# A change to a kernel

A Trainium2 kernel in raw Bass. Each change is traced through the code before it is run; then its result is given, and at the end why.

## The inputs

From the reference program:

~~~python
kernel_name = 'mk_audio_tower_d1_tok_audfeat512_r4_2a58a2'
~~~

The reference program's inputs, by name, type and shape:

~~~text
x: float32 [128, 750, 32]
L0_tok_W: float32 [512, 128]
L0_tok_b: float32 [128]
L0_attn_Wq: float32 [8, 128, 64]
L0_attn_Wk: float32 [8, 128, 64]
L0_attn_Wv: float32 [8, 128, 128]
L0_attn_Wlt: float32 [1024, 128]
L0_ffn_Wr: float32 [128, 8]
L0_ffn_br: float32 [8]
L0_ffn_W1: float32 [8, 128, 512]
L0_ffn_b1: float32 [8, 512]
L0_ffn_W2: float32 [8, 512, 128]
L0_ffn_b2: float32 [8, 128]
~~~

## The kernel

This version passes the check below. Parts that the changes do not touch are left out, as marked.

~~~python
from contextlib import ExitStack
import concourse.bass as bass
from concourse import mybir
ALU = mybir.AluOpType
ACT = mybir.ActivationFunctionType
F32 = mybir.dt.float32
F32R = mybir.dt.float32r
I32 = mybir.dt.int32
AX_X = mybir.AxisListType.X
P = 128
B, L, FEAT = 128, 750, 32
PATCH, STRIDE = 16, 8
S = (L - PATCH) // STRIDE + 1
D = 128
H, E = 8, 64
NE, FF = 8, 512
FC = FF // P
EPS = 1e-5
T = B * S
ROW = STRIDE * FEAT
NROW = S + 1
KC = ROW // P
GB = 4
NG = B // GB
GT = GB * S
HH = H // 2
UN = 2 * GB
LAG_S, LAG_T, LAG_TK, LAG_M, LAG_V = 1, 2, 3, 4, 8
CT = 512
NCH = T // CT
RT = CT // P
NT = T // P
TURNS = 4
LAG_P = 2
AC = H * D // P
ROWW = D + 4
TT = 512
TR = TT // P
ROOM = T + TT
# ... lines 40 to 46 stand in the diff
SETUP = 9
assert 2 * T % TT == 0 and T % CT == 0 and GT <= 512 and HH * S == GT and H * S * D == S * H * D
def at_least(eng, sem, value):
    if isinstance(value, int) and value <= 0:
        return
    eng.wait_ge(sem, value)
# ... lines 53 to 57 left out
def exists(g):
    return not isinstance(g, int) or 0 <= g < NG
def build(nc, x, tok_w, tok_b, wq, wk, wv, wlt, wr, br, w1, b1, w2, b2, out):
# ... lines 61 to 66 stand in the diff
    with ExitStack() as ctx, nc.allow_non_contiguous_dma("biases once"):
        def sb(name, shape, dt=F32, stack=ctx):
            return stack.enter_context(nc.sbuf_tensor(name, shape, dt))
        def sem(name):
            return ctx.enter_context(nc.semaphore(name))
        ident = sb("ident", [P, P])
        center = sb("center", [P, P])
        average = sb("average", [P, P])
        ones = sb("ones", [P, P])
        before = sb("before", [P, P])
        wlt_h = sb("wlt_h", [P, AC, D], F32R)
        wlt_l = sb("wlt_l", [P, AC, D], F32R)
        w1_h = sb("w1_h", [D, NE * FF], F32R)
        w1_l = sb("w1_l", [D, NE * FF], F32R)
        loading = ExitStack()
        w2room = sb("w2room", [P, NE, WB], stack=loading)
        loading.close()
# ... lines 84 to 94 left out
        hch0 = sb("hch0", [D, CT])
        first = ExitStack()
        tokw = sb("tokw", [P, 2 * KC, D], stack=first)
# ... lines 98 to 111 left out
        xnT = sb("xnT", [D, 2, GT], stack=first)
        xn_h = sb("xn_h", [D, GT], F32R, stack=first)
        xn_l = sb("xn_l", [D, GT], F32R, stack=first)
        xtok_h = sb("xtok_h", [S, 2, GB, D], F32R, stack=first)
        xtok_l = sb("xtok_l", [S, 2, GB, D], F32R, stack=first)
        z = sb("z", [D, 2, GB, H, S], stack=first)
        peak = sb("peak", [S, 2, HH], stack=first)
        cent = sb("cent", [S, 2, HH, S], stack=first)
        expo = sb("expo", [S, 2, HH, S], stack=first)
        total = sb("total", [S, 2, HH], stack=first)
        inv = sb("inv", [S, 2, HH], stack=first)
        prob = sb("prob", [S, 2, HH, S], stack=first)
        probT_h = sb("probT_h", [S, 2, HH, S], F32R, stack=first)
        probT_l = sb("probT_l", [S, 2, HH, S], F32R, stack=first)
# ... lines 126 to 128 left out
        val = sb("val", [D, 2, GB, HH, S], stack=first)
        w1last_a = w2room[:].rearrange("p e n -> p (e n)")[:, 2 * H * GT:2 * H * GT + NE // 2 * FF]
# ... lines 131 to 136 stand in the diff
        second = ExitStack()
        arow = [arow0, sb("arow1", [P, RT, H * D], stack=second)]
        hch = [hch0, sb("hch1", [D, CT], stack=second)]
        aT_h = sb("aT_h", [P, TURNS, CT], F32R, stack=second)
        aT_l = sb("aT_l", [P, TURNS, CT], F32R, stack=second)
        h1 = sb("h1", [D, 2, CT], stack=second)
        sqB = sb("sqB", [D, CT], stack=second)
        hcB = sb("hcB", [D, CT], stack=second)
        varB = sb("varB", [P, RT], stack=second)
        rstdB = sb("rstdB", [P, 2, RT], stack=second)
        lg = sb("lg", [P, RT, NE], stack=second)
        eq = sb("eq", [P, RT, NE], stack=second)
        key = sb("key", [P, RT, NE], stack=second)
        one1 = sb("one1", [P, RT, NE], stack=second)
        one2 = sb("one2", [P, RT, NE], stack=second)
        mask = sb("mask", [P, RT, NE], F32R, stack=second)
        place = sb("place", [P, RT, NE], stack=second)
        top = sb("top", [P, 8, RT], stack=second)
        base = sb("base", [P, NE], stack=second)
        posf = sb("posf", [P, 2, RT], stack=second)
# ... lines 157 to 163 stand in the diff
        starts = sb("starts", [P, 1], stack=second)
        holds = sb("holds", [P, NE], stack=second)
        jump = sb("jump", [P, NE], stack=second)
        tile_no = sb("tile_no", [TILES, 1], stack=second)
        past = sb("past", [TILES, NE], stack=second)
        jumps = sb("jumps", [TILES, NE], stack=second)
        ahead = sb("ahead", [TILES, 1], stack=second)
        entry = sb("entry", [TILES, 2], stack=second)
        second.close()
        third = ExitStack()
        tin = sb("tin", [P, XRING, TR, ROWW], stack=third)
# ... lines 175 to 177 left out
        x_h = sb("x_h", [D, 2, TT], F32R, stack=third)
        x_l = sb("x_l", [D, 2, TT], F32R, stack=third)
        hid_h = sb("hid_h", [P, FC, TT], F32R, stack=third)
        hid_l = sb("hid_l", [P, FC, TT], F32R, stack=third)
# ... lines 182 to 187 stand in the diff
        count_ps, hc_ps = bank[5], bank[6]
        var_ps = count_ps[:, 192:192 + RT]
        cum_ps, ntile_ps, row_ps = res_ps[:, 0:NE], res_ps[:, 64:64 + NE], hc_ps[0:1, 0:2 * TILES]
        xt_ps, hid_ps, y_ps, yt_ps = bank[0], bank[1:5], bank[5:7], bank[7]
        ws_small, ws_tok, ws_qk, ws_v, ws_lt, ws_1, ws_2 = (sem(n) for n in (
            "ws_small", "ws_tok", "ws_qk", "ws_v", "ws_lt", "ws_1", "ws_2"))
        cs = sem("cs")
        qkT_done, qkT_kept, pair_done, pair_kept = (sem(n) for n in ("qkT_done", "qkT_kept", "pair_done", "pair_kept"))
        split_v, split_lt, high_kept, low_kept, split_c = (sem(n) for n in (
            "split_v", "split_lt", "high_kept", "low_kept", "split_c"))
        ws_b1, ws_last, w1_based, ws_b2 = (sem(n) for n in ("ws_b1", "ws_last", "w1_based", "ws_b2"))
        x_in = [sem("x_in0"), sem("x_in1")]
        xT_done, xT_kept, h_done, h_kept, h_out = (sem(n) for n in ("xT_done", "xT_kept", "h_done", "h_kept", "h_out"))
        hc_done, sq_kept, hcs_kept, var_done, var_kept, rstd_kept, diag_kept, spread_done = (sem(n) for n in (
            "hc_done", "sq_kept", "hcs_kept", "var_done", "var_kept", "rstd_kept", "diag_kept", "spread_done"))
        xnT_kept, xnh_kept, xnl_kept, xn_done, xtokh_kept, xtokl_kept = (sem(n) for n in (
            "xnT_kept", "xnh_kept", "xnl_kept", "xn_done", "xtokh_kept", "xtokl_kept"))
        z_done, z_kept = sem("z_done"), sem("z_kept")
        score_done, peak_kept, cent_kept, exp_kept, total_kept, inv_kept = (sem(n) for n in (
            "score_done", "peak_kept", "cent_kept", "exp_kept", "total_kept", "inv_kept"))
        prob_kept, probT_done, probTh_kept, probTl_kept = (sem(n) for n in (
            "prob_kept", "probT_done", "probTh_kept", "probTl_kept"))
        mix_done, mixh_kept, mixl_kept, val_done, val_kept = (sem(n) for n in (
            "mix_done", "mixh_kept", "mixl_kept", "val_done", "val_kept"))
        val_out = [sem("val_out0"), sem("val_out1")]
        a_in = [sem("a_in0"), sem("a_in1")]
        aT_done, aTh_kept, aTl_kept, proj_done, h1_kept = (sem(n) for n in (
            "aT_done", "aTh_kept", "aTl_kept", "proj_done", "h1_kept"))
        hc2_done, sq2_kept, hcs2_kept, var2_done, var2_kept, rstd2_kept = (sem(n) for n in (
            "hc2_done", "sq2_kept", "hcs2_kept", "var2_done", "var2_kept", "rstd2_kept"))
        lg_done, route, mask_kept, gap_kept, gapexp_kept, count_done, posi_kept = (sem(n) for n in (
            "lg_done", "route", "mask_kept", "gap_kept", "gapexp_kept", "count_done", "posi_kept"))
        tok_done, trow_kept, res_done, res_kept, goal_kept = (sem(n) for n in (
            "tok_done", "trow_kept", "res_done", "res_kept", "goal_kept"))
# ... lines 222 to 234 stand in the diff
        block = ctx.enter_context(nc.Block())
        mm = nc.tensor.matmul
        def three(dst, wh, wl, vh, vl, start, stop):
            mm(dst, wh, vh, start=start, stop=False)
            mm(dst, wh, vl, start=False, stop=False)
            return mm(dst, wl, vh, start=False, stop=stop)
# ... lines 241 to 262 left out
        def blocks(eng, total, size, step):
            for n in range(size):
                step(n, 0, n)
            with eng.Fori(1, total // size) as i:
                for q in range(size):
                    step(size * i + q, i, q)
            for n in range(total // size * size, total):
                step(n, n // size, n % size)
        def tiles(eng, step):
            for n in range(XRING):
                step(n, 0, n)
            with eng.Fori(1, (TILES - 2) // XRING) as i:
                for q in range(XRING):
                    step(XRING * i + q, i, q)
            for n in range((TILES - 2) // XRING * XRING, TILES + 1):
                step(n, n // XRING, n % XRING)
        def is_tile(n):
            return not isinstance(n, int) or 0 <= n < TILES
# ... lines 281 to 284 left out
        def lay_pads(eng, experts):
            eng.wait_ge(padi_kept, 1)
            for e in experts:
                row = eng.value_load(padi[0:1, e:e + 1], min_val=e * ROOM, max_val=e * ROOM + T)
                eng.dma_start(sorted_dram[bass.ds(row, TT), :].rearrange("(p r) w -> p r w", p=P),
                              blank[:]).then_inc(pads_in, 16)
        def first_part_computed(eng):
            eng.wait_ge(h_out, 16 * NG)
            eng.wait_ge(val_kept, H * NG)
        def first_part_over(eng):
            eng.wait_ge(h_out, 16 * NG)
            for half in (0, 1):
                eng.wait_ge(val_out[half], 16 * NG)
        @block.sync
        def _(sp):
            def load_x(g, i, q):
                at_least(sp, xT_done, KC * (g - 1))
                if isinstance(g, int):
                    src = x_rows[g * GB:(g + 1) * GB, 0:NROW * ROW]
                else:
                    src = x_rows[bass.ds(g * GB, GB), 0:NROW * ROW]
                sp.dma_start(xin[:, q], src.rearrange("b (r c) -> r b c", c=ROW)).then_inc(x_in[q], 16)
            def store_h(g):
                at_least(sp, h_kept, g + 1)
                dst = h_dram[:, g * GT:(g + 1) * GT] if isinstance(g, int) else h_dram[:, bass.ds(g * GT, GT)]
                sp.dma_start(dst, hT[:]).then_inc(h_out, 16)
            def load_a(c, i, q):
                at_least(sp, aT_done, AC * (c - 1))
                at_least(sp, h1_kept, c - 1)
                if isinstance(c, int):
# ... lines 315 to 321 stand in the diff
            sp.dma_start(wv_raw, wv.rearrange("h d f -> d h f")).then_inc(ws_v, 16)
            load_x(1, 0, 1)
            store_h(0)
            def step(g, k, i, q):
# ... lines 326 to 330 left out
                if isinstance(g, int) and g == NG - 1 and k == 0:
                    sp.wait_ge(low_kept, NE)
                    for half in (0, 1):
                        sp.wait_ge(val_out[half], 16 * (CT // GT + 1))
                    load_a(0, 0, 0)
                gv, h = back(g, k, LAG_V)
                if h % HH == HH - 1 and exists(gv):
                    half = h // HH
                    at_least(sp, val_kept, H * gv + h + 1)
                    dst = ax_in[gv * GB:(gv + 1) * GB] if isinstance(gv, int) else ax_in[bass.ds(gv * GB, GB)]
                    sp.dma_start(dst[:, :, half * HH:(half + 1) * HH, :].rearrange("b f h i -> f b (h i)"),
                                 val[:, half].rearrange("f b h i -> f b (h i)")).then_inc(val_out[half], 16)
            steps_first(sp, step)
# ... lines 344 to 357 stand in the diff
                at_least(sp, hid_done, FC * (n - 1))
                for half, src in ((0, w1_h), (1, w1_l)):
                    sp.dma_start(w1t[:, q % 2, half].bitcast(F32),
                                 src[:, bass.ds(e * FF, FF)].bitcast(F32)).then_inc(w1_in[q % 2], 16)
            def load_w2(n, q):
                e = sp.value_load(whosei[0:1, bass.ds(n, 1)], min_val=0, max_val=NE - 1)
                at_least(sp, part_done, FC * (n - 1))
                sp.dma_start(w2t[:, q % 2].bitcast(F32), w2s[:].rearrange("p e n -> p (e n)")[:, bass.ds(e * WB, WB)].bitcast(F32)
# ... lines 366 to 374 stand in the diff
            sp.wait_ge(h1_kept, NCH)
            sp.wait_ge(low_kept, 2 * NE)
            sp.wait_ge(ws_b2, 16)
            lay_pads(sp, range(0, NE, 2))
            sp.wait_ge(table, 1)
# ... lines 380 to 402 stand in the diff
            def const(ins):
                count[0] += 1
# ... lines 405 to 407 left out
            const(pool.memset(average[:], 1.0 / D))
# ... lines 409 to 413 left out
            const(pool.affine_select(out=ident[:], in_=ident[:], compare_op=ALU.not_equal, fill=1.0, base=0,
                                     pattern=[[-1, P]], channel_multiplier=1))
            const(pool.affine_select(out=center[:], in_=center[:], compare_op=ALU.not_equal, fill=1.0 - 1.0 / D,
                                     base=0, pattern=[[-1, P]], channel_multiplier=1))
            const(pool.affine_select(out=before[:], in_=before[:], compare_op=ALU.is_gt, fill=0.0, base=0,
                                     pattern=[[1, P]], channel_multiplier=-1))
# ... lines 420 to 425 left out
            def scale_prob(g, k):
# ... lines 427 to 430 left out
                nc.gpsimd.tensor_tensor(prob[:, k % 2], expo[:, k % 2],
                                        inv[:, k % 2].unsqueeze(2).to_broadcast([S, HH, S]), ALU.mult).then_inc(prob_kept, 1)
            def root(g):
                at_least(pool, var_kept, g + 1)
                at_least(pool, diag_kept, g)
                nc.gpsimd.tensor_tensor(rstdA[:], varA[:], power[0:S, :], ALU.pow).then_inc(rstd_kept, 1)
# ... lines 437 to 442 left out
            def step(g, k, i, q):
# ... lines 444 to 459 left out
                if isinstance(g, int) and g == 1:
# ... lines 461 to 463 left out
                    at = slice(k * FF, (k + 1) * FF)
# ... lines 465 to 475 left out
            def lay(ins):
                laid[0] += 1
                ins.then_inc(goal_kept, 1)
                pool.wait_ge(goal_kept, laid[0])
            lay(pool.iota(base[:], pattern=[[ROOM, NE]], base=0, channel_multiplier=0,
# ... lines 481 to 487 stand in the diff
            lay(pool.iota(tile_no[:], pattern=[[0, 1]], base=0, channel_multiplier=1,
                          allow_small_or_imprecise_dtypes=True))
# ... lines 490 to 500 stand in the diff
                at_least(pool, mask_kept, c - 1)
                nc.gpsimd.tensor_tensor(rstdB[:, q], varB[:], power[:], ALU.pow).then_inc(rstd2_kept, 1)
            def set_goals(c, q):
                pool_waits((scattered[q], 16 * 2 * RT * (c // 2) if isinstance(c, int) else 8 * 2 * RT * (c - q)))
                nc.gpsimd.tensor_copy(trow[:, q, :, :, D:D + 1].bitcast(I32), goal[:].unsqueeze(3)).then_inc(goal_kept, 1)
                pool_waits((goal_kept, LAID + 2 * c + 1))
                nc.gpsimd.tensor_scalar(goal[:], goal[:], float(CT), None, ALU.add).then_inc(goal_kept, 1)
            def scatter(c, q, choice):
                if choice == 0:
                    pool_waits((goal_kept, LAID + 2 * c + 2), (trow_kept, c + 1), (posi_kept, c + 1))
                for r in range(RT):
                    pool.indirect_dma_start(
                        out=sorted_dram, out_offset=bass.IndirectOffsetOnAxis(ap=posi[:, q, choice, r:r + 1], axis=0),
                        in_=trow[:, q, choice, r], in_offset=None).then_inc(scattered[q], 16)
            def chunk(c, i, q, more):
                after_first = not isinstance(c, int) or c > 0
                root2(c, q)
                if after_first:
                    for choice in (0, 1):
                        scatter(c - 1, 1 - q, choice)
                set_goals(c, q)
                if isinstance(c, int) and c in (1, 2):
                    for e in range(4 * c - 4, 4 * c):
                        low_w(w2raw[:, e, :, 1], w2split[:, e, :, 0], w2split[:, e, :, 1], NE + e)
# ... lines 525 to 545 stand in the diff
            act.dma_start(tokb[:], tok_b.rearrange("(d o) -> d o", o=1)).then_inc(ws_small, 16)
            act.dma_start(raw[:, 0:H * E], wq.rearrange("h d e -> d h e")).then_inc(ws_qk, 16)
# ... lines 548 to 552 left out
            def keep_xT(g, c):
                at_least(act, xT_done, KC * g + c + 1)
                at_least(act, h_done, g)
                A(xT[:, c], front_ps[c][:, 0:GB * NROW].rearrange("p (b r) -> p b r", b=GB), ACT.Copy).then_inc(xT_kept, 1)
            def keep_h(g):
# ... lines 558 to 560 left out
                A(hT[:], front_ps[0][:, 0:GT], ACT.Identity, bias=tokb[:]).then_inc(h_kept, 1)
            def keep_sq(g):
                at_least(act, hc_done, g + 1)
                at_least(act, var_done, g)
                A(sqA[:], front_ps[1][:, 0:GT], ACT.Square).then_inc(sq_kept, 1)
            def keep_hc(g):
                at_least(act, xnT_kept, g)
                A(hcA[:], front_ps[1][:, 0:GT], ACT.Copy).then_inc(hcs_kept, 1)
            def keep_xnh(g, q):
# ... lines 570 to 572 left out
                A(xn_h[:], xnT[:, q], ACT.Copy).then_inc(xnh_kept, 1)
            def keep_xtokh(g, q):
                at_least(act, xn_done, g + 1)
                at_least(act, mix_done, UN * (g - 1))
                A(xtok_h[:, q], front_ps[1][0:S, :].rearrange("t (b d) -> t b d", b=GB), ACT.Copy).then_inc(xtokh_kept, 1)
            def keep_z(g, h, q):
                at_least(act, z_done, H * g + h + 1)
                at_least(act, score_done, UN * (g - 1))
                A(z[:, q, :, h, :], front_ps[h % 2][:, 0:GT].rearrange("d (b j) -> d b j", b=GB),
                  ACT.Copy).then_inc(z_kept, 1)
# ... lines 583 to 592 left out
            def step(g, k, i, q):
                more = exists(g + 1)
                gt, kt = back(g, k, LAG_TK)
                if exists(gt):
# ... lines 597 to 599 left out
                    A(probT_h[:, kt % 2], probT_ps[kt % 2][0:S, 0:GT].rearrange("j (h i) -> j h i", h=HH),
                      ACT.Copy).then_inc(probTh_kept, 1)
# ... lines 602 to 608 left out
                def exponentials():
                    if exists(g):
# ... lines 611 to 613 left out
                        A(expo[:, k % 2], cent[:, k % 2], ACT.Exp, scale=1.0 / E).then_inc(exp_kept, 1)
                def keep_mix():
                    gm, km = back(g, k, LAG_M)
                    if exists(gm):
                        n = UN * gm + km
                        half, b = km // GB, km % GB
                        at_least(act, mix_done, n + 1)
                        at_least(act, val_done, H * gm + HH * half - HH)
                        A(mix_h[:, half * HH:(half + 1) * HH, b, :],
                          mix_ps[:, 0:GT].rearrange("d (h i) -> d h i", h=HH), ACT.Copy).then_inc(mixh_kept, 1)
# ... lines 624 to 634 left out
                if exists(gv):
                    a = H * gv + h
                    half = h // HH
# ... lines 638 to 640 left out
                    A(val[:, half, :, h % HH, :], val_ps[:, 0:GT].rearrange("f (b i) -> f b i", b=GB),
                      ACT.Copy).then_inc(val_kept, 1)
# ... lines 643 to 650 left out
                if isinstance(g, int) and g == 1:
                    act.wait_ge(w1_based, k + 1)
                    A(w1_h[:, k * FF:(k + 1) * FF], raw[:, k * FF:(k + 1) * FF], ACT.Copy).then_inc(high_kept, 1)
            steps_first(act, step)
            first_part_computed(act)
            def keep_aTh(c, j):
# ... lines 657 to 659 left out
                A(aT_h[:, j % TURNS], turn_ps[j % TURNS][:], ACT.Copy).then_inc(aTh_kept, 1)
            def keep_sq2(c):
                at_least(act, hc2_done, c + 1)
                at_least(act, var2_done, c)
                A(sqB[:], hc_ps[:], ACT.Square).then_inc(sq2_kept, 1)
                at_least(act, tok_done, c)
                A(hcB[:], hc_ps[:], ACT.Copy).then_inc(hcs2_kept, 1)
            def keep_trow(c, q):
                at_least(act, tok_done, c + 1)
                at_least(act, rstd2_kept, c + 1)
                at_least(act, scattered[q], 16 * 2 * RT * (c // 2) if isinstance(c, int) else 8 * 2 * RT * (c - q))
                act.wait_ge(goal_kept, SETUP)
                for r in range(RT):
# ... lines 673 to 682 stand in the diff
            for j in range(AC):
                keep_aTh(0, j)
            def chunk(c, i, q, more):
                for j in range(AC):
                    if more:
                        keep_aTh(c + 1, j)
# ... lines 689 to 695 stand in the diff
                    if isinstance(c, int) and c in (1, 2) and j >= AC - 4:
                        act.wait_ge(ws_2, 16 * NE)
                        e = 4 * c + j - AC
                        A(w2split[:, e, :, 0], w2raw[:, e, :, 1], ACT.Copy).then_inc(high_kept, 1)
            steps_second(act, chunk)
            lay_pads(act, range(1, NE, 2))
            def keep_x(n, q):
                at_least(act, xt_done, n + 1)
                at_least(act, hid_done, FC * (n - 1))
                A(x_h[:, q % 2], xt_ps[:], ACT.Copy).then_inc(xh_kept, 1)
            def keep_hid(n, f):
                at_least(act, hid_done, FC * n + f + 1)
                at_least(act, part_done, FC * (n - 1) + f + 1)
                A(hid_h[:, f], hid_ps[f][:], ACT.Relu).then_inc(hidh_kept, 1)
            def keep_yT(m, b):
                at_least(act, part_done, FC * (m + 1))
                at_least(act, yt_done, m - 1)
                A(yT[:, b], y_ps[b][:], ACT.Identity, bias=b2t[:, b:b + 1]).then_inc(yT_kept, 1)
            keep_x(0, 0)
            def tile(n, i, q):
# ... lines 716 to 722 left out
                if is_tile(n + 1):
                    keep_x(n + 1, q + 1)
# ... lines 725 to 730 stand in the diff
            dve.wait_ge(cs, 9)
            for j in range(4):
# ... lines 733 to 741 left out
            def keep_var(g):
                at_least(dve, var_done, g + 1)
                at_least(dve, rstd_kept, g)
                V.tensor_scalar(varA[:], front_ps[0][0:S, 0:GB], EPS, None, ALU.add).then_inc(var_kept, 1)
            def keep_diag(g):
                at_least(dve, rstd_kept, g + 1)
                at_least(dve, spread_done, g)
                V.tensor_tensor(diag[:], ident[0:S, 0:S].unsqueeze(1).to_broadcast([S, GB, S]),
                                rstdA[:].unsqueeze(2).to_broadcast([S, GB, S]), ALU.mult).then_inc(diag_kept, 1)
# ... lines 751 to 781 left out
            def step(g, k, i, q):
                gs, ks = back(g, k, LAG_S)
                if exists(gs):
                    n = UN * gs + ks
                    at_least(dve, exp_kept, n + 1)
                    V.tensor_reduce(total[:, ks % 2], expo[:, ks % 2], AX_X, ALU.add).then_inc(total_kept, 1)
# ... lines 788 to 816 left out
                if exists(gm):
                    n = UN * gm + km
                    half, b = km // GB, km % GB
                    at_least(dve, mixh_kept, n + 1)
                    V.tensor_tensor(mix_l[:, half * HH:(half + 1) * HH, b, :],
                                    mix_ps[:, 0:GT].rearrange("d (h i) -> d h i", h=HH),
                                    mix_h[:, half * HH:(half + 1) * HH, b, :].bitcast(F32),
# ... lines 824 to 827 left out
                if isinstance(g, int) and g == 0:
# ... lines 829 to 836 left out
            def keep_h1(c, i, q):
                at_least(dve, proj_done, AC * (c + 1))
                if isinstance(c, int):
                    dve.wait_ge(a_in[q], 32 * (c // 2 + 1))
# ... lines 841 to 847 stand in the diff
                V.tensor_scalar(varB[:], var_ps, EPS, None, ALU.add).then_inc(var2_kept, 1)
            step_no = [0]
# ... lines 850 to 854 left out
            def take_logits(c, q):
# ... lines 856 to 860 left out
                link(c, V.tensor_tensor(lg[:], lg[:], brs[:].unsqueeze(1).to_broadcast([P, RT, NE]), ALU.add))
# ... lines 862 to 872 left out
            def chosen(c):
                at_least(dve, count_done, c)
                V.tensor_tensor(mask[:], one1[:], one2[:], ALU.add).then_inc(mask_kept, 1)
# ... lines 876 to 881 left out
            def rows_of(c, q):
                at_least(dve, count_done, c + 1)
                dve.wait_ge(goal_kept, SETUP)
# ... lines 885 to 924 left out
            weigh(NCH - 1)
            rows_of(NCH - 1, (NCH - 1) % 2)
            done = [0]
            def then(ins):
                done[0] += 1
                ins.then_inc(route, 1)
                dve.wait_ge(route, NR * NCH + done[0])
            V.tensor_copy(padi[:], base[0:1, :]).then_inc(padi_kept, 1)
            then(V.tensor_tensor(held[:], base[:], ebase[:], ALU.subtract))
            V.tensor_scalar(holds[0:MOST], held[0:MOST], starts[0:MOST, 0:1], None, ALU.is_gt).then_inc(holds_kept, 1)
            dve.wait_ge(counted, 1)
            then(V.tensor_tensor(past[:], tile_no[:].to_broadcast([TILES, NE]), cum_ps[0:TILES], ALU.is_ge))
            then(V.tensor_scalar(jump[:], ntile_ps, -float(TT), float(ROOM), ALU.mult, ALU.add))
            then(V.tensor_reduce(ahead[:], past[:], AX_X, ALU.add))
            then(V.tensor_scalar(entry[:, 0:1], ahead[:], float(NE - 1), None, ALU.min))
            then(V.tensor_tensor(jumps[:], past[:], jump[0:TILES], ALU.mult))
            then(V.tensor_reduce(ahead[:], jumps[:], AX_X, ALU.add))
            then(V.scalar_tensor_tensor(ahead[:], tile_no[:], float(TT), ahead[:], ALU.mult, ALU.add))
            V.tensor_scalar(entry[:, 1:2], ahead[:], float(SPARE_ROW), None, ALU.min).then_inc(entries_kept, 1)
            dve.wait_ge(listed, 1)
            then(V.tensor_copy(whosei[:], row_ps[:, 0:TILES]))
            V.tensor_copy(wherei[:], row_ps[:, TILES:2 * TILES]).then_inc(table, 1)
            def low_x(n, q):
                at_least(dve, xh_kept, n + 1)
                V.tensor_tensor(x_l[:, q % 2], xt_ps[:], x_h[:, q % 2].bitcast(F32), ALU.subtract).then_inc(xl_kept, 1)
            def low_hid(n, f):
                at_least(dve, hidh_kept, FC * n + f + 1)
                V.scalar_tensor_tensor(hid_l[:, f], hid_ps[f][:], 0.0, hid_h[:, f].bitcast(F32),
# ... lines 953 to 959 stand in the diff
            def tile(n, i, q):
                if is_tile(n):
# ... lines 962 to 965 left out
                if is_tile(n):
                    low_hid(n, 3)
# ... lines 968 to 973 stand in the diff
            def turn_x(g, c, i, q):
                at_least(pe, z_kept, H * g - 1 + c)
# ... lines 976 to 981 left out
            def embed(g):
                n = 0
                for c in range(KC):
                    at_least(pe, xT_kept, KC * g + c + 1)
                    for late in (0, 1):
                        ins = mm(front_ps[0][:, 0:GT], tokw[:, late * KC + c], xT[:, c, :, late:late + S],
# ... lines 988 to 998 left out
            def spread(g):
                at_least(pe, diag_kept, g + 1)
                mm(front_ps[0][:, 0:GT], ones[0:S, :], diag[:], start=True, stop=True).then_inc(spread_done, 1)
# ... lines 1002 to 1041 left out
            def step(g, k, i, q):
                more = exists(g + 1)
                if exists(g):
                    n = UN * g + k
                    half, b = k // GB, k % GB
# ... lines 1047 to 1097 left out
            def turn_a(c, j, q):
                m = AC * c + j
                if j == 0:
                    if isinstance(c, int):
                        pe.wait_ge(a_in[q], 32 * (c // 2 + 1))
                    else:
                        pe.wait_ge(a_in[q], 16 * (c - q + 2))
# ... lines 1105 to 1116 left out
            def centre2(c, q):
                at_least(pe, h1_kept, c + 1)
                at_least(pe, hcs2_kept, c)
                mm(hc_ps[:], center[:], h1[:, q], start=True, stop=True).then_inc(hc2_done, 1)
# ... lines 1121 to 1178 left out
            pe.wait_ge(trow_kept, NCH)
# ... lines 1180 to 1182 left out
            pe.wait_ge(entries_kept, 1)
# ... lines 1184 to 1187 left out
            pe.wait_ge(table, 1)
            pe.wait_ge(posi_kept, NCH)
            pe.wait_ge(trow_kept, NCH)
            pe.wait_ge(res_kept, NCH)
# ... lines 1192 to 1213 left out
            def turn_y(m, b):
# ... lines 1215 to 1218 left out
                ins.then_inc(yt_done, 1)
# ... lines 1220 to 1244 left out
def kernel(**inputs):
# ... lines 1246 to 1250 left out
    arrays, args = {}, []
    for name in _INS:
# ... lines 1253 to 1259 stand in the diff
~~~

## The check

Each version is built for the chip and then run in the instruction-level simulator with its race detector on. The run must end, and the outputs must be finite and agree with the reference within bounds. A version can fail by a data race, a semaphore race, a deadlock, NaN or inf, wrong values, a read of memory that it has not written, or a refusal by the build. The simulator fills memory that was never written with NaN and refuses most reads of bytes that still belong to an earlier tile.

## Change 1, to the kernel above

~~~diff
--- before.py
+++ after.py
@@ -40,7 +40,8 @@
 TILES = 2 * T // TT + NE - 1
 SPARE_ROW = NE * ROOM
 SORTED_ROWS = SPARE_ROW + TT
-OUT_ROWS = T + TT
+Y_ROWS = 2 * T + TT
+FIN = 4
 MOST = T // TT
 XRING = 4
 WB = FC * 2 * D
@@ -61,6 +62,7 @@
     ax_dram = nc.dram_tensor("ax_scratch", (T * H * D,), F32, kind="Internal").ap()
     h_dram = nc.dram_tensor("h_scratch", (D, T), F32, kind="Internal").ap()
     sorted_dram = nc.dram_tensor("sorted_scratch", (SORTED_ROWS, ROWW), F32, kind="Internal").ap()
+    y_dram = nc.dram_tensor("y_scratch", (Y_ROWS, D), F32, kind="Internal").ap()
     ax_in = ax_dram.rearrange("(b f h i) -> b f h i", f=D, h=H, i=S)
     ax_rows = ax_dram.rearrange("(t c) -> t c", c=H * D)
     x_rows = x.rearrange("b l f -> b (l f)")
@@ -131,6 +133,7 @@
         w1last = (w1last_a, w1last_b[:])
         wv_raw = val[:].rearrange("d a b h i -> d (a b h i)")[:, 0:H * D].rearrange("d (h f) -> d h f", h=H)
         first.close()
+        h1tok = sb("h1tok", [P, NT, D])
         padi = sb("padi", [1, NE], I32)
         whosei = sb("whosei", [1, TILES], I32)
         wherei = sb("wherei", [1, TILES], I32)
@@ -157,7 +160,6 @@
         posi = sb("posi", [P, 2, 2, RT], I32, stack=second)
         goal = sb("goal", [P, 2, RT], stack=second)
         trow = sb("trow", [P, 2, 2, RT, ROWW], stack=second)
-        res = sb("res", [P, 2, RT, D], stack=second)
         blank = sb("blank", [P, TR, ROWW], stack=second)
         ebase = sb("ebase", [P, NE], stack=second)
         held = sb("held", [P, NE], stack=second)
@@ -182,6 +184,10 @@
         yT = sb("yT", [D, 2, TT], stack=third)
         ytok = sb("ytok", [P, 2, TR, D], stack=third)
         third.close()
+        fourth = ExitStack()
+        yin = sb("yin", [P, FIN, 2, RT, D], stack=fourth)
+        osb = sb("osb", [P, FIN, RT, D], stack=fourth)
+        fourth.close()
         bank = [ctx.enter_context(nc.psum_tensor(f"bank{i}", [P, 512], F32)) for i in range(8)]
         front_ps, score_ps, probT_ps, mix_ps, val_ps = bank[0:2], bank[2:4], bank[4:6], bank[6], bank[7]
         turn_ps, proj_ps, tok_ps, res_ps = (bank[0], bank[1], bank[4], bank[7]), bank[2], bank[3], bank[3]
@@ -222,13 +228,16 @@
         scattered = [sem("scattered0"), sem("scattered1")]
         passed, counted, entries_kept, listed = (sem(n) for n in ("passed", "counted", "entries_kept", "listed"))
         padi_kept, holds_kept = sem("padi_kept"), sem("holds_kept")
-        table, pads_in, spares_in, dump_in = (sem(n) for n in ("table", "pads_in", "spares_in", "dump_in"))
-        res_out = [sem("res_out0"), sem("res_out1")]
+        table, pads_in, spares_in = (sem(n) for n in ("table", "pads_in", "spares_in"))
         tile_in = [sem(f"tile_in{i}") for i in range(XRING)]
         w1_in, w2_in = ([sem(f"{n}{i}") for i in (0, 1)] for n in ("w1_in", "w2_in"))
         xt_done, xh_kept, xl_kept = (sem(n) for n in ("xt_done", "xh_kept", "xl_kept"))
         hid_done, hidh_kept, hidl_kept, part_done = (sem(n) for n in ("hid_done", "hidh_kept", "hidl_kept", "part_done"))
-        yT_kept, yt_done, ytok_kept, added = (sem(n) for n in ("yT_kept", "yt_done", "ytok_kept", "added"))
+        yT_kept, yt_done, ytok_kept = (sem(n) for n in ("yT_kept", "yt_done", "ytok_kept"))
+        y_out = [sem("y_out0"), sem("y_out1")]
+        y_in = [sem(f"y_in{i}") for i in range(FIN)]
+        sum1_kept, sum2_kept = sem("sum1_kept"), sem("sum2_kept")
+        out_sent = [sem(f"out_sent{i}") for i in range(FIN)]
         Z_FIRST = {5: (1,), 6: (3,), 7: (6,)}
         Z_THEN = {4: (0,), 5: (2,), 6: (4, 5), 7: (7,)}
         NR = 22
@@ -315,7 +324,7 @@
                     rows, cols = ax_rows[c * CT:(c + 1) * CT, :], h_dram[:, c * CT:(c + 1) * CT]
                 else:
                     rows, cols = ax_rows[bass.ds(c * CT, CT), :], h_dram[:, bass.ds(c * CT, CT)]
-                sp.dma_start(arow[q][:], rows.rearrange("(r p) n -> p r n", p=P)).then_inc(a_in[q], 16)
+                sp.dma_start(arow[q][:], rows.rearrange("(p r) n -> p r n", p=P)).then_inc(a_in[q], 16)
                 sp.dma_start(hch[q][:], cols).then_inc(a_in[q], 16)
             load_x(0, 0, 0)
             sp.dma_start(tokw[:], tok_w.rearrange("(c p) d -> p c d", p=P)).then_inc(ws_tok, 16)
@@ -344,14 +353,9 @@
             first_part_computed(sp)
             load_a(1, 0, 1)
             first_part_over(sp)
-            def store_res(c, q):
-                at_least(sp, res_kept, c + 1)
-                sl = slice(c * CT, (c + 1) * CT) if isinstance(c, int) else bass.ds(c * CT, CT)
-                sp.dma_start(out[sl, :].rearrange("(r p) d -> p r d", p=P), res[:, q]).then_inc(res_out[q], 16)
             def chunk(c, i, q, more):
                 if not isinstance(c, int) or c + 2 < NCH:
                     load_a(c + 2, i + 1, q)
-                store_res(c, q)
             steps_second(sp, chunk)
             def load_w1(n, q):
                 e = sp.value_load(whosei[0:1, bass.ds(n, 1)], min_val=0, max_val=NE - 1)
@@ -366,9 +370,9 @@
                              ).then_inc(w2_in[q % 2], 16)
                 at_least(sp, yT_kept, n - 1)
                 sp.dma_start(b2t[:, q % 2:q % 2 + 1], b2T[:, bass.ds(e, 1)]).then_inc(w2_in[q % 2], 16)
-            def load_tile(n, q):
+            def load_tile(n, i, q):
                 row = sp.value_load(wherei[0:1, bass.ds(n, 1)], min_val=0, max_val=SORTED_ROWS - TT)
-                at_least(sp, added, 16 * TR * (n - XRING + 1))
+                at_least(sp, y_out[q % 2], 16 * TR * (2 * i + q // 2 - 1))
                 sp.dma_start(tin[:, q], sorted_dram[bass.ds(row, TT), :].rearrange("(p r) w -> p r w", p=P)
                              ).then_inc(tile_in[q], 16)
             sp.wait_ge(proj_done, AC * NCH)
@@ -380,23 +384,31 @@
             for n in (0, 1):
                 load_w1(n, n)
                 load_w2(n, n)
-            for half in (0, 1):
-                sp.wait_ge(res_out[half], 16 * ((NCH + 1 - half) // 2))
             sp.wait_ge(pads_in, 16 * NE)
             sp.wait_ge(spares_in, 16)
             for half in (0, 1):
                 sp.wait_ge(scattered[half], 16 * 2 * RT * ((NCH + 1 - half) // 2))
-            load_tile(0, 0)
-            load_tile(1, 1)
+            load_tile(0, 0, 0)
+            load_tile(1, 0, 1)
             def tile(n, i, q):
                 if not isinstance(n, int) or n + 2 < TILES:
-                    load_tile(n + 2, (q + 2) % XRING)
+                    load_tile(n + 2, i + (q + 2) // XRING, (q + 2) % XRING)
                 if not isinstance(n, int) or 2 <= n + 1 < TILES:
                     load_w2(n + 1, q + 1)
                 if not isinstance(n, int) or n + 2 < TILES:
                     load_w1(n + 2, q)
             tiles(sp, tile)
-            sp.wait_ge(added, 16 * TR * TILES)
+            for half in (0, 1):
+                sp.wait_ge(y_out[half], 16 * TR * ((TILES + 1 - half) // 2))
+            def rows(ap, c, first):
+                sl = slice(first + c * CT, first + (c + 1) * CT) if isinstance(c, int) else bass.ds(c * CT + first, CT)
+                return ap[sl, :].rearrange("(p r) d -> p r d", p=P)
+            def load_y(c, i, q):
+                at_least(sp, sum2_kept, c - FIN + 1)
+                for choice in (0, 1):
+                    sp.dma_start(yin[:, q, choice], rows(y_dram, c, (1 - choice) * T)).then_inc(y_in[q], 16)
+            blocks(sp, NCH, FIN, load_y)
+            sp.wait_ge(sum2_kept, NCH)
         @block.gpsimd
         def _(pool):
             count = [0]
@@ -481,7 +493,7 @@
                           allow_small_or_imprecise_dtypes=True))
             lay(pool.iota(ebase[:], pattern=[[ROOM, NE]], base=0, channel_multiplier=0,
                           allow_small_or_imprecise_dtypes=True))
-            lay(pool.iota(goal[:], pattern=[[0, 2], [P, RT]], base=0, channel_multiplier=1,
+            lay(pool.iota(goal[:], pattern=[[-T, 2], [1, RT]], base=T, channel_multiplier=RT,
                           allow_small_or_imprecise_dtypes=True))
             lay(pool.iota(starts[:], pattern=[[0, 1]], base=0, channel_multiplier=TT,
                           allow_small_or_imprecise_dtypes=True))
@@ -490,11 +502,10 @@
             lay(pool.memset(trow[:, :, :, :, D:ROWW], 0.0))
             lay(pool.memset(trow[:, :, :, :, D - 1:D], 1.0))
             lay(pool.memset(blank[:], 0.0))
-            lay(pool.iota(blank[:, :, D:D + 1].bitcast(I32), pattern=[[1, TR]], base=T, channel_multiplier=TR))
+            lay(pool.iota(blank[:, :, D:D + 1].bitcast(I32), pattern=[[1, TR]], base=2 * T, channel_multiplier=TR))
             LAID = laid[0]
             assert LAID == SETUP
             pool.dma_start(sorted_dram[SPARE_ROW:SPARE_ROW + TT, :].rearrange("(p r) w -> p r w", p=P), blank[:]).then_inc(spares_in, 16)
-            pool.dma_start(out[T:T + TT, :].rearrange("(p r) d -> p r d", p=P), blank[:, :, 0:D]).then_inc(dump_in, 16)
             def root2(c, q):
                 at_least(pool, var2_kept, c + 1)
                 at_least(pool, trow_kept, c - 1)
@@ -525,21 +536,21 @@
             steps_second(pool, chunk)
             for choice in (0, 1):
                 scatter(NCH - 1, (NCH - 1) % 2, choice)
-            for half in (0, 1):
-                pool.wait_ge(res_out[half], 16 * ((NCH + 1 - half) // 2))
-            pool.wait_ge(dump_in, 16)
             def tile(n, i, q):
                 m = n - 1
                 if is_tile(m):
                     b = (q - 1) % XRING
                     pool_waits((tile_in[b], 16 * ((m // XRING if isinstance(m, int) else i - int(q == 0)) + 1)),
-                               (ytok_kept, m + 1),
-                               (added, 16 * TR * m))
+                               (ytok_kept, m + 1))
                     for r in range(TR):
                         pool.indirect_dma_start(
-                            out=out, out_offset=bass.IndirectOffsetOnAxis(ap=tin[:, b, r, D:D + 1].bitcast(I32), axis=0),
-                            in_=ytok[:, b % 2, r], in_offset=None, compute_op=ALU.add).then_inc(added, 16)
+                            out=y_dram, out_offset=bass.IndirectOffsetOnAxis(ap=tin[:, b, r, D:D + 1].bitcast(I32), axis=0),
+                            in_=ytok[:, b % 2, r], in_offset=None).then_inc(y_out[b % 2], 16)
             tiles(pool, tile)
+            def add_second(c, i, q):
+                at_least(pool, sum1_kept, c + 1)
+                nc.gpsimd.tensor_tensor(osb[:, q], osb[:, q], yin[:, q, 1], ALU.add).then_inc(sum2_kept, 1)
+            blocks(pool, NCH, FIN, add_second)
         @block.scalar
         def _(act):
             A = nc.scalar.activation
@@ -673,10 +684,10 @@
                     ins = A(trow[:, q, :, r, 0:D - 1], tok_ps[:, r * D:(r + 1) * D - 1].unsqueeze(1).to_broadcast([P, 2, D - 1]),
                             ACT.Copy, scale=rstdB[:, q, r:r + 1])
                 ins.then_inc(trow_kept, 1)
-            def keep_res(c, q):
+            def keep_res(c):
                 at_least(act, res_done, c + 1)
-                at_least(act, res_out[q], 16 * (c // 2) if isinstance(c, int) else 8 * (c - q))
-                A(res[:, q], res_ps[:].rearrange("p (r d) -> p r d", r=RT), ACT.Copy).then_inc(res_kept, 1)
+                dst = h1tok[:, c * RT:(c + 1) * RT] if isinstance(c, int) else h1tok[:, bass.ds(c * RT, RT)]
+                A(dst, res_ps[:].rearrange("p (r d) -> p r d", r=RT), ACT.Copy).then_inc(res_kept, 1)
             def keep_gapexp(c):
                 at_least(act, gap_kept, c + 1)
                 A(top[:, 3], top[:, 2], ACT.Exp).then_inc(gapexp_kept, 1)
@@ -689,7 +700,7 @@
                     if j == 1:
                         keep_sq2(c)
                     if j == 3:
-                        keep_res(c, q)
+                        keep_res(c)
                     if j == AC - 1:
                         keep_trow(c, q)
                         keep_gapexp(c)
@@ -725,6 +736,13 @@
                 if is_tile(n):
                     keep_hid(n, 3)
             tiles(act, tile)
+            def send(c, i, q):
+                at_least(act, sum2_kept, c + 1)
+                sl = slice(c * CT, (c + 1) * CT) if isinstance(c, int) else bass.ds(c * CT, CT)
+                act.dma_start(out[sl, :].rearrange("(p r) d -> p r d", p=P), osb[:, q]).then_inc(out_sent[q], 16)
+            blocks(act, NCH, FIN, send)
+            for q in range(FIN):
+                act.wait_ge(out_sent[q], 16 * ((NCH - q + FIN - 1) // FIN))
         @block.vector
         def _(dve):
             V = nc.vector
@@ -841,7 +859,8 @@
                 else:
                     dve.wait_ge(a_in[q], 16 * (c - q + 2))
                 at_least(dve, res_done, c - 1)
-                V.tensor_tensor(h1[:, q], proj_ps[:], hch[q][:], ALU.add).then_inc(h1_kept, 1)
+                V.tensor_tensor(h1[:, q].rearrange("d (r p) -> d r p", r=RT), proj_ps[:].rearrange("d (r p) -> d r p", r=RT),
+                                hch[q][:].rearrange("d (p r) -> d r p", r=RT), ALU.add).then_inc(h1_kept, 1)
             def keep_var2(c):
                 at_least(dve, var2_done, c + 1)
                 at_least(dve, rstd2_kept, c)
@@ -953,7 +972,10 @@
                                        ALU.max, ALU.subtract).then_inc(hidl_kept, 1)
             def weigh_y(m, b):
                 at_least(dve, yt_done, m + 1)
-                at_least(dve, added, 16 * TR * (m - 1))
+                if isinstance(m, int):
+                    at_least(dve, y_out[b % 2], 16 * TR * (m // 2))
+                else:
+                    dve.wait_ge(y_out[b % 2], 8 * TR * (m - b % 2))
                 V.tensor_tensor(ytok[:, b % 2], yt_ps[:].rearrange("p (r d) -> p r d", r=TR),
                                 tin[:, b, :, D + 1:D + 2].to_broadcast([P, TR, D]), ALU.mult).then_inc(ytok_kept, 1)
             low_x(0, 0)
@@ -968,6 +990,13 @@
                 if is_tile(n - 1):
                     weigh_y(n - 1, (q - 1) % XRING)
             tiles(dve, tile)
+            def add_first(c, i, q):
+                at_least(dve, y_in[q], 32 * (i + 1))
+                at_least(dve, out_sent[q], 16 * i)
+                res = h1tok[:, c * RT:(c + 1) * RT] if isinstance(c, int) else h1tok[:, bass.ds(c * RT, RT)]
+                V.tensor_tensor(osb[:, q], yin[:, q, 0], res, ALU.add).then_inc(sum1_kept, 1)
+            dve.wait_ge(res_kept, NCH)
+            blocks(dve, NCH, FIN, add_first)
         @block.tensor
         def _(pe):
             pe.wait_ge(cs, 9)
@@ -1253,7 +1282,7 @@
         a = _np.ascontiguousarray(inputs[name])
         arrays[f"in_{name}_dram"] = a
         args.append(nc.dram_tensor(f"in_{name}_dram", a.shape, _mybir.dt.from_np(a.dtype), kind="ExternalInput").ap())
-    args.append(nc.dram_tensor("out_0_dram", (OUT_ROWS, D), F32, kind="ExternalOutput").ap())
+    args.append(nc.dram_tensor("out_0_dram", (T, D), F32, kind="ExternalOutput").ap())
     build(nc, *args)
     r = _run(nc, [arrays], core_ids=[0])
-    return r.results[0]["out_0_dram"][:T].reshape(B, S, D)
+    return r.results[0]["out_0_dram"].reshape(B, S, D)
~~~

### Trace

1. The hunks, in order.
 - Constants: Y_ROWS = 2T+TT replaces OUT_ROWS; FIN = 4.
 - y_dram is new DRAM scratch.
 - h1tok [P, NT, D] is allocated after `first.close()` and is permanent; res leaves `second`; yin and osb form `fourth`.
 - Semaphores: dump_in, res_out and added leave; y_out, y_in, sum1_kept, sum2_kept and out_sent arrive.
 - load_a reads rows "(p r)"; keep_h1 reorders hch to match.
 - store_res goes; load_tile waits on y_out; load_y is added.
 - goal and blank get new destinations; the scatter goes to y_dram without accumulate and without the wait on `added`.
 - add_first, add_second and send are added; keep_res writes h1tok; out has T rows.

2. Constants: S = 92, T = 11776, NCH = 23, RT = 4, NT = 92, TILES = 46 + 7 = 53, GT = 368, NG = 32. Y_ROWS = 24064.

3. Token order. arow[p, r] is now token c·512 + 4p + r. keep_h1 writes h1 column r·128+p from hch column 4p+r, the same token. proj column r·128+p comes from the turned arow r, as before. Does goal agree? base T, [-T, 2], [1, RT], multiplier 4: choice 0 is T+4p+r and choice 1 is 4p+r, then +512 per chunk. load_y reads choice 0 from first = T and choice 1 from 0, as "(p r)". h1tok slot c·4+r at partition p is the same token. The indexing agrees.

4. y_out counts. Each tile adds 64 to y_out[parity]. load_tile for n = 4i+q must follow the scatter of n-4, which needs n//2 - 1 = 2i + q//2 - 1 tiles of that parity. n = 4: one tile, 64. n = 2: zero. n = 52 (i = 13, q = 0): 25 tiles, which are 0, 2, ..., 48. This holds. weigh_y(m) waits for m//2 tiles of its parity, so tile m-2 is finished before ytok is rewritten. The dynamic form 32·(m - parity) equals 64·(m//2). The scatter of m follows ytok_kept m+1, so no later tile of one parity can fill an earlier count. The final waits are 27 and 26 tiles, total 53.

5. The final phase. yin slot q is loaded again after sum2_kept ≥ c-3, so chunk c-4 is consumed by both adders: sum2 follows sum1. osb is rewritten after out_sent 16·i. y_in waits for 32(i+1), and the next load of that slot follows sum2. out_sent ends at 6, 6, 6, 5 trips for 23 chunks: (23-q+3)//4 gives 6, 6, 6, 5. yin is written by SP after y_out is complete; that covers ytok and tin readers. All y rows 0..2T-1 are written, since each choice has its own row. The GpSimd add takes SBUF operands only, which is legal.

6. Does osb or yin lie over bytes still in use by DVE, ACT or PE? All y_out complete means every weigh_y and the chain before it are finished. The question closes.

7. Dump rows. The removed line is `(added, 16 * TR * m)`, which finished tile m-1 before tile m was scattered. blank's index is 2T + 4p + r, the same 512 rows for every pad copy, and the spare rows hold the same indices. Are two tiles with pads ever next to each other? Tiles beyond the last expert's take `min(ahead, SPARE_ROW)`, so every unused tile reads the spare rows and writes y_dram rows 23552..24063. Used tiles number the sum of the ceilings, between 46 and 53, commonly about 50, so about three unused tiles stand together at the end, and the last expert's partial tile is directly before them.

8. What orders tile m's scatter with tile m+1's? The pool now waits only for tile_in and ytok_kept m+2. weigh_y(m+1) waits on the other parity, which is tile m-1. Tile m's own y_out is not waited for. The Trainium skill states that two DMAs through one queue are not ordered and that the ordering a kernel author has is the completion semaphore. Two writes to the same dump rows are therefore unordered. The bytes are never read, so values are unharmed, but it is still an unordered write pair. Whether the detector sees it depends on its following the indirect rows.

9. h1tok's space. It takes 92·128·4 = 47104 bytes per partition at the old bottom of `first`, and pushes `second` up by that much. Who still reads `first`? `first_part_computed` waits for h_out and val_kept only, not val_out; ACT uses it before `keep_aTh`. The last val_out DMAs may still be reading val.

10. Where is val? Printed members before it: tokw 2048, xnT 2944, xn_h and xn_l 2944, xtok 8192, z 23552, cent and expo 5888, prob 2944, probT 5888, in all about 54.4 KB, plus lines 98 to 111, which hold xin (8192 if double buffered), xT, hT, sqA, hcA and diag, about 17 KB or more. So val begins at about 71 KB or higher and is 11776 long. mix appears to lie in w2room, since w1last_a begins at 2·H·GT there.

11. Where does `second` now reach? 47104 + about 480; arow1 to 63968; hch1 to 66016; aT_h and aT_l to 82400; h1 to 86496; sqB and hcB to 90592; small tensors to about 91840; trow to 100288; blank to 102400. Formerly, with res, it ended near 60 KB, below val. Now val between about 71 and 100 KB meets aT, h1, sqB or trow.

12. Is the first write there ordered after val_out? keep_aTh(0, j) needs aT_done of chunk 0, whose load_a(0) waited only for val_out of groups 0 and 1. load_a(1) precedes `first_part_over(sp)`. So ACT's first aT, sqB or DVE's h1 writes can overlap the last reads of val, of group 31. Pool's own wait before its lays is among left-out lines, as is the exact place of val; that limits certainty.

13. Weighing. The arithmetic of tokens and counts holds. Two places remain where nothing printed orders two accesses: the shifted `second` against the last val_out reads, probable given the layout sum, and the repeated dump rows of neighbouring spare tiles. The first would be met earlier. The forecast is a data race, with a sizeable chance that the hidden layout and an indulgent view of indirect writes let it pass.

Verdict before the run: it fails with a data race (chance of passing: 40 in 100).

### Result

The version failed with a data race.

~~~text
RaceCondition: Single-core race (core 0)
WRITE(y_scratch) without proper synchronization with prior op WRITE(y_scratch) that updates y_out0 to 1664, but this WRITE only waited on y_out0 >= 1600. Both are SDMA packets (numbered per (queue, engine) ring, over the whole run, in the order their producers registered them): prior is packet #401 on SWDGE queue 0 (qPoolDynamic) engine 10; current is packet #402 on SWDGE queue 0 (qPoolDynamic) engine 0: different SDMA engines of one queue, and nothing but a waited semaphore orders packets across engines. Remedy: wait the earlier DMA's semaphore before issuing the later one, or keep every pack [cut]
Prior Instruction I-2077 :  PL DMACopy out=[dt.float32@y_scratch_set:[[128, 24064], [1, 128]]] in=[dt.float32@ytok_set+384:[[1024, 128], [1, 128]], dt.int32@tin_set+1580:[[2112, 128], [1, 1]], R[Pool_last_index_2075]] queue=qPoolDynamic mode=Copy oob_is_err=True cce_op=AluOpType.bypass single_packet=False ant_dge_precooked=False  update:S[y_out0]+=16
Current Instruction I-2083 :  PL DMACopy out=[dt.float32@y_scratch_set:[[128, 24064], [1, 128]]] in=[dt.float32@ytok_set+512:[[1024, 128], [1, 128]], dt.int32@tin_set+1712:[[2112, 128], [1, 1]], R[Pool_last_index_2081]] queue=qPoolDynamic mode=Copy oob_is_err=True cce_op=AluOpType.bypass single_packet=False ant_dge_precooked=False  update:S[y_out1]+=16
~~~

## Trying a fix

Step 8, with step 7's shared dump rows, found this. The prior I-2077 is tile 50's last scatter (`y_out0` reaches 1664, ring packet #401, engine 10); the current I-2083 is tile 51's first (packet #402, engine 0), covered only to 1600. The pool must await tile m-1.

~~~diff
--- before.py
+++ after.py
@@ -542,5 +542,6 @@
                     b = (q - 1) % XRING
                     pool_waits((tile_in[b], 16 * ((m // XRING if isinstance(m, int) else i - int(q == 0)) + 1)),
-                               (ytok_kept, m + 1))
+                               (ytok_kept, m + 1),
+                               (y_out[1 - b % 2], 8 * TR * (m + b % 2)))
                     for r in range(TR):
                         pool.indirect_dma_start(
~~~

Before tile m the pool now waits for every earlier tile of the other parity: 8·4·(51+1) = 1664 for tile 51, and 0 for tile 0. Older tiles were already ordered through `weigh_y`. The awaited scatters are issued earlier, so no cycle arises, and the next increment of that semaphore follows the wait. The final sums have not run yet; their counts and slot reuse agree, so a hidden second fault is the lesser risk. Chance of passing: 88 in 100.

The patched version passed the check.

The passing run confirms that waiting for the other parity clears the report and that the final sums run; it was not run on a chip. The patch cures the race but orders more than needed: every tile waits for its predecessor, though only dump rows are shared. It puts back the order that the removed wait on `added` gave. "The pool must await tile m-1" is too strong: separate dump rows for tiles in flight together would also serve. A new `blank` alone would not be enough, since every unused tile reads the one spare block.

## Why change 1 failed

Two DMA writes to one row are not ordered by being issued on one queue; here a wait on the first's completion semaphore would order them, and the check asks for that order even if nobody reads the row. The message names `y_scratch` but no row; that the shared rows are the dump rows follows from the code, since each token and choice has a row of its own. The rule comes from the message, and the Trainium skill's DMA page agrees: being on one queue does not order two DMA writes; a wait on the first's completion semaphore does. Before the change `(added, 16 * TR * m)` protected these writes. The checker alone objects: `load_y` reads rows below 2T, so the dump rows are never read.

The trace in hindsight. Steps 7 and 8 decided it: shared dump rows, and only the other parity waited for. Step 13 is false in "The first would be met earlier": the run got as far as tiles 50 and 51, long after the layout would have met val, and reported only two writes of `y_scratch`. Steps 10 to 12 rested on left-out lines for the place of val and for the waits, so "probable" was a guess. The patched version keeps that layout and passes, so the check found no race there; whether a wait or the layout closes it is not printed. Step 8's doubt whether the detector follows the indirect rows is answered too, likely yes, since tiles 0 and 1 raised nothing.

To carry over. When a change drops a wait that serialised scatters, check whether any two that can now be in flight together share a destination row, the padding rows that nobody reads included.
